# A change to a kernel

A Trainium2 kernel in raw Bass. Each change is traced through the code before it is run; then its result is given, and at the end why.

## The inputs

From the reference program:

~~~python
kernel_name = 'mk_adj_resnorm_d1_adj_r2_5a28fe'
_drawn_inputs = setup_inputs
def setup_inputs(seed: int=0):
    np.random.seed(seed)
    _w = jnp.asarray
    def _rec_inputs():
        import jax
        import jax.numpy as jnp
        _gk = jax.random.key(seed)
        x = 7.22e-05 + 1 * jax.random.normal(jax.random.fold_in(_gk, 1), (128, 128, 512), jnp.float32)
        _a = jax.random.bernoulli(jax.random.fold_in(_gk, 2), 0.125, (128, 128, 128))
        _a = jnp.logical_or(_a, jnp.swapaxes(_a, -1, -2))
        _a = jnp.logical_or(_a, jnp.eye(128, dtype=bool))
        _af = _a.astype(jnp.float32)
        _af = _af * jax.random.uniform(jax.random.fold_in(_gk, 3), (128, 128, 128), jnp.float32, 0.05, 4.42607)
        adj = _af
        return (x, adj)
    x, adj = _rec_inputs()
    def _L0_gnn_setup():
        import jax, jax.numpy as jnp
        import numpy as np
        NUM_HEADS = 16
        key = jax.random.key(seed)
        ks = jax.random.split(key, 7)
        B, N, D = (16, 256, 512)
        return {'x': jax.random.normal(ks[0], (B, N, D), dtype=jnp.float32), 'spatial_encoding': jax.random.normal(ks[1], (B, N, N), dtype=jnp.float32), 'edge_encoding': jax.random.normal(ks[2], (B, N, N), dtype=jnp.float32), 'Wq': jax.random.normal(ks[3], (D, D), dtype=jnp.float32) * D ** (-0.5), 'Wk': jax.random.normal(ks[4], (D, D), dtype=jnp.float32) * D ** (-0.5), 'Wv': jax.random.normal(ks[5], (D, D), dtype=jnp.float32) * D ** (-0.5), 'Wo': jax.random.normal(ks[6], (D, D), dtype=jnp.float32) * D ** (-0.5)}
    _L0_gnn_all = _L0_gnn_setup()
    _L0_gnn_in = {k: v for k, v in _L0_gnn_all.items() if k in ('Wq', 'Wk', 'Wv', 'Wo')}
    del _L0_gnn_all
    return {'x': x, 'adj': adj, 'L0_gnn_Wq': _L0_gnn_in['Wq'], 'L0_gnn_Wk': _L0_gnn_in['Wk'], 'L0_gnn_Wv': _L0_gnn_in['Wv'], 'L0_gnn_Wo': _L0_gnn_in['Wo']}
def setup_inputs(seed=0):
    import zlib
    import numpy as np
    out = dict(_drawn_inputs(seed))
    spreads = {}
    factors = {}
    for name, (base, spread) in spreads.items():
        noise = np.random.default_rng([zlib.crc32(name.encode()), seed]).standard_normal(out[name].shape)
        drawn = base * np.exp(spread * noise) if base else spread * noise
        out[name] = jnp.asarray(drawn.astype(out[name].dtype))
    for name, factor in factors.items():
        out[name] = (out[name] * factor).astype(out[name].dtype)
    return out
~~~

## The kernel

This version passes the check below. Parts that the changes do not touch are left out, as marked.

~~~python
from contextlib import ExitStack
import concourse.bass as bass
# ... lines 3 to 8 stand in the diff
P = 128
GRAPHS = 128
NODES = 128
D = 512
HEADS = 16
HD = D // HEADS
CH = D // P
TILES = CH
TH = HEADS // TILES
GG = 4
GROUPS = GRAPHS // GG
# ... lines 20 to 44 stand in the diff
    g, t = f // TILES, f % TILES
    if f < 0:
        plan, g = BEFORE, 0
    elif f == PHASES:
        plan = AFTER
    elif g == GROUPS - 1:
# ... lines 51 to 65 stand in the diff
def o_slot(g, tile):
# ... lines 67 to 79 stand in the diff
            return ctx.enter_context(nc.sbuf_tensor(name, shape, dt))
        def bank(name):
            return ctx.enter_context(nc.psum_tensor(name, [P, 512], F32))
        def sem(name):
            return ctx.enter_context(nc.semaphore(name))
# ... lines 85 to 88 left out
        xt_lo = sb("xt_lo", [P, PAIR, CH, 512], F32R)
        q_sb = sb("q_sb", [P, 2, 512])
        k_sb = sb("k_sb", [P, 2, 512])
        v_sb = sb("v_sb", [P, PAIR, GG, D])
        x_sb = sb("x_sb", [P, GG, D])
# ... lines 94 to 110 stand in the diff
        mean_var = sb("mean_var", [P, GG, 2])
        ln_tmp = sb("ln_tmp", [P, 7])
        rstd = sb("rstd", [P, GG])
        shift = sb("shift", [P, GG])
        last_mean_var = sb("last_mean_var", [P, GG, 2])
        two_tmp = sb("two_tmp", [P, 7, 2])
# ... lines 117 to 122 stand in the diff
        consts = sem("consts")
        CONSTS = 11
        w_loaded = {(kind, c): sem(f"w{kind}_loaded{c}") for kind in ORDER for c in range(CH)}
        w_hi_done = sem("w_hi_done")
        w_lo_done = sem("w_lo_done")
# ... lines 128 to 134 stand in the diff
        xt_hi_done = sem("xt_hi_done")
        xt0_lo_done = sem("xt0_lo_done")
        xt_lo_done = sem("xt_lo_done")
        made = {kind: sem(f"{kind}_made") for kind in "qkvo"}
        v_copied = sem("v_copied")
        q_copied = sem("q_copied")
# ... lines 141 to 152 stand in the diff
        normalised = sem("normalised")
        o_hi_done = sem("o_hi_done")
        o_lo_done = sem("o_lo_done")
        added = sem("added")
        stats_done = sem("stats_done")
        mean_done = sem("mean_done")
# ... lines 159 to 177 stand in the diff
        @block.sync
        def _(sp):
            def stage_w(kind, c):
                sp.dma_start(w_stage[kind][:, c], {"q": wq_d, "v": wv_d, "o": wo_d}[kind][:, c]
# ... lines 182 to 206 stand in the diff
                stage_w("q", c)
            for c in range(CH):
                stage_w("v", c)
            sp.dma_start(adj_sb[:, 0], adj_d[0]).then_inc(adj_loaded[0], 16)
            for c in range(CH):
# ... lines 212 to 239 stand in the diff
            pool.memset(ones, 1.0).then_inc(consts, 1)
            pool.memset(eps, EPS).then_inc(consts, 1)
# ... lines 242 to 247 left out
            pool.affine_select(out=ident[:, :], in_=ident[:, :], compare_op=ALU.not_equal, fill=1.0,
                               base=0, pattern=[[-1, P]], channel_multiplier=1).then_inc(consts, 1)
# ... lines 250 to 255 stand in the diff
                    pool.wait_ge(xt_hi_done, CH * g + c + 1)
                    rest(xt_lo[:, g % PAIR, c, :], xt_raw[:, c % 2, :], xt_hi[:, g % PAIR, c, :]).then_inc(xt_lo_done, 1)
            def ln(f, s):
                todo = slots(f)
# ... lines 260 to 263 left out
                ve, minus_mean, y, vy, vyy, half, left = (ln_tmp[:, c:c + 1] for c in range(7))
# ... lines 265 to 285 left out
            def ln_two(g, half, call):
# ... lines 287 to 304 left out
                pool.tensor_tensor(vyy, vy, y, ALU.mult).then_inc(pool_step, 1)
                own(5)
                pool.tensor_tensor(half_vyy, vyy, minus_half, ALU.mult).then_inc(pool_step, 1)
                own(6)
                pool.tensor_tensor(left, half_vyy, one_and_half, ALU.add).then_inc(pool_step, 1)
                own(7)
                pool.tensor_tensor(to_rstd[:, two], y, left, ALU.mult).then_inc(pool_step, 1)
                own(8)
                pool.tensor_tensor(to_shift[:, two], minus_mean, to_rstd[:, two], ALU.mult).then_inc(rstd_done, 2)
            for c in range(CH):
                pool.wait_ge(xt_hi_done, CH + c + 1)
                rest(xt_lo[:, 1, c, :], xt_stage[1, c], xt_hi[:, 1, c, :]).then_inc(xt_lo_done, 1)
            for c in range(CH):
# ... lines 318 to 329 stand in the diff
        @block.tensor
        def _(pe):
            def split_product(out, chunks, lhs_hi, lhs_lo, rhs_hi, rhs_lo, before=None, early=None):
                if before and early:
                    for c in range(chunks):
# ... lines 335 to 338 left out
                        last = pe.matmul(out, lhs_hi(c), rhs_lo(c), start=False, stop=(c == chunks - 1))
# ... lines 340 to 345 left out
                for c in range(chunks):
                    last = pe.matmul(out, lhs_hi(c), rhs_hi(c), start=False, stop=(c == chunks - 1))
                return last
# ... lines 349 to 365 stand in the diff
                out = product_bank(kind, g, index)[:, :]
                par = g % PAIR
                w, cols = WEIGHT[kind], slice(index * P, (index + 1) * P)
                if kind in "qk":
                    last = split_product(out, CH, lambda c: w_hi[:, w, c, cols], lambda c: w_lo[:, w, c, cols],
                                         lambda c: xt_hi[:, par, c, :], lambda c: xt_lo[:, par, c, :], before, early)
                elif kind == "v":
                    last = split_product(out, CH, lambda c: xt_hi[:, par, c, cols], lambda c: xt_lo[:, par, c, cols],
                                         lambda c: w_hi[:, w, c, :], lambda c: w_lo[:, w, c, :], before)
                else:
                    last = split_product(out, CH, lambda c: o_hi[:, o_slot(g, c), cols],
                                         lambda c: o_lo[:, o_slot(g, c), cols],
                                         lambda c: w_hi[:, w, c, :], lambda c: w_lo[:, w, c, :], before)
                last.then_inc(made[kind], 1)
            def first_product(kind, index):
                def early(c):
                    pe.wait_ge(xt_hi_done, c + 1)
                    pe.wait_ge(w_hi_done, c + 1)
                def before(c):
                    if kind == "k":
                        pe.wait_ge(xt0_lo_done, c + 1)
                    n = CH * ORDER.index(kind) + c + 1
# ... lines 388 to 405 stand in the diff
                pe.wait_ge(q_copied, f + 1)
                if f:
                    pe.wait_ge(biased, GG * f)
                slot = f % TILES % 2
                for i in range(GG):
                    nodes = slice(i * NODES, (i + 1) * NODES)
                    for h in range(TH):
                        rows = slice(HD * h, HD * (h + 1))
                        last = pe.matmul(ps_s[h][:, nodes], q_sb[rows, slot, nodes], k_sb[rows, slot, nodes],
                                         start=True, stop=True)
                last.then_inc(scores_done, 1)
            def values(f, quads, out):
# ... lines 418 to 431 stand in the diff
                    if g == 0:
                        pe.wait_ge(w_hi_done, 4 * CH)
                        pe.wait_ge(wo_lo_done, CH)
                    pe.wait_ge(o_lo_done, TILES * (g + 1))
                weight_product("o", g, index)
            def last_output(index, tiles):
                g = GROUPS - 1
                w, cols, out = WEIGHT["o"], slice(index * P, (index + 1) * P), product_bank("o", g, index)[:, :]
                for c in tiles:
                    hi, lo = o_hi[:, o_slot(g, c), cols], o_lo[:, o_slot(g, c), cols]
                    pe.matmul(out, lo, w_hi[:, w, c, :], start=(c == 0), stop=False)
                    pe.matmul(out, hi, w_lo[:, w, c, :], start=False, stop=False)
                    last = pe.matmul(out, hi, w_hi[:, w, c, :], start=False, stop=(c == TILES - 1))
                return last
            pe.wait_ge(consts, CONSTS)
            for n in range(9):
                pe.matmul(ps_s[0][:, 0:P], ident[:, :], ident[:, :], start=True, stop=True)
# ... lines 449 to 460 stand in the diff
                        continue
                    if kind == "v" and index == 0:
                        pe.wait_ge(xt_hi_done, CH * (g + 1))
                        pe.wait_ge(xt_lo_done, CH * g)
                    if kind == "o":
# ... lines 466 to 495 stand in the diff
        @block.scalar
        def _(act):
            def copy(out, in_, scale=1.0):
                return act.activation(out, in_, ACT.Copy, scale=scale)
            def take(f, s):
                todo = slots(f)
                if not -len(todo) <= s < len(todo) or todo[s][0] == "o":
                    return
                kind, g, index = todo[s]
                in_ = ps_w[USE[kind, g, index] % BANKS][:, :]
                act.wait_ge(made[kind], count(kind, g, index))
                if kind == "v":
                    copy(v_sb[:, g % PAIR, index, :], in_).then_inc(v_copied, 1)
                elif kind == "q":
                    copy(q_sb[:, index % 2, :], in_, SCALE).then_inc(q_copied, 1)
                else:
                    copy(k_sb[:, index % 2, :], in_).then_inc(k_copied, 1)
            def weight_hi(kind):
                for c in range(CH):
                    act.wait_ge(w_loaded[kind, c], 16)
                    copy(w_hi[:, WEIGHT[kind], c, :], w_stage[kind][:, c]).then_inc(w_hi_done, 1)
# ... lines 517 to 526 left out
            def normalise(f, s):
                todo = slots(f)
                if -len(todo) <= s < len(todo) and todo[s][0] == "o":
                    _, g, i = todo[s]
                    n = count("o", g, i)
                    if f == LAST:
                        n = GG * (GROUPS - 1)
                    act.wait_ge(rstd_done, n)
                    row = x_row(g, i)
                    act.activation(row, row, ACT.Identity, scale=rstd[:, i:i + 1],
                                   bias=shift[:, i:i + 1]).then_inc(normed, 1)
            def normalise_last(i):
                act.wait_ge(rstd_done, GG * (GROUPS - 1) + 2 * (i // 2) + 2)
                row = x_row(GROUPS - 1, i)
# ... lines 541 to 560 stand in the diff
                    act.wait_ge(made["o"], GG * (g - 1))
                act.wait_ge(values_done, f + 1)
                copy(o_hi[:, o_slot(g, t), :], ps_o[:, :]).then_inc(o_hi_done, 1)
            def values_hi_half(half):
                cols = slice(2 * P * half, 2 * P * (half + 1))
                bank = last_values_bank(half)
                act.wait_ge(made["o"], GG * (GROUPS - 2))
                act.wait_ge(values_done, PHASES + half)
                copy(o_hi[:, o_slot(GROUPS - 1, TILES - 1), cols], bank[:, cols]).then_inc(o_hi_done, 1)
            for c in range(CH):
                act.dma_start(w_stage["k"][:, c], wk_d[:, c]).then_inc(w_loaded["k", c], 16)
            for c in range(CH):
                staged_hi(0, c)
                act.wait_ge(w_loaded["k", c], 16)
                copy(w_hi[:, WEIGHT["k"], c, :], w_stage["k"][:, c]).then_inc(w_hi_done, 1)
            weight_hi("q")
            take(-1, 0)
            weight_hi("v")
            take(-1, 1)
# ... lines 580 to 626 stand in the diff
                normalise_last(i)
        @block.vector
        def _(dve):
            def rest(out, whole, hi):
                return dve.tensor_tensor(out, whole, hi.bitcast(F32), ALU.subtract)
            def weight_lo(kind, c):
                dve.wait_ge(w_hi_done, CH * ORDER.index(kind) + c + 1)
                w = WEIGHT[kind]
                rest(w_lo[:, w, c, :], w_stage[kind][:, c], w_hi[:, w, c, :]).then_inc(w_lo_done, 1)
            def double_adj(g):
                dve.wait_ge(adj_loaded[g % PAIR], 16 * (g // PAIR + 1))
                adj = adj_sb[:, g % PAIR].rearrange("p a b -> p (a b)")
                dve.tensor_scalar(adj, adj, 2.0, None, ALU.mult).then_inc(adj_done, 1)
            def values_lo(f):
                g, t = f // TILES, f % TILES
                slot = o_slot(g, t)
                dve.wait_ge(o_hi_done, f + 1)
                rest(o_lo[:, slot, :], ps_o[:, :], o_hi[:, slot, :]).then_inc(o_lo_done, 1)
            def values_lo_half(half):
                cols = slice(2 * P * half, 2 * P * (half + 1))
                bank = last_values_bank(half)
                slot = o_slot(GROUPS - 1, TILES - 1)
                dve.wait_ge(o_hi_done, PHASES + half)
                rest(o_lo[:, slot, cols], bank[:, cols], o_hi[:, slot, cols]).then_inc(o_lo_done, 1)
            def add(f, s):
                todo = slots(f)
                if not -len(todo) <= s < len(todo) or todo[s][0] != "o":
                    return
# ... lines 655 to 664 stand in the diff
                todo = slots(f)
                if not -len(todo) <= s < len(todo) or todo[s][0] != "o":
                    return
                kind, g, i = todo[s]
                n = count(kind, g, i)
                dve.wait_ge(added, n)
                if n > 2:
                    dve.wait_ge(mean_done, n - 2)
                dve.bn_stats(ln_stats[:, i % 2], x_row(g, i)).then_inc(stats_done, 1)
                dve.wait_ge(stats_done, n)
                dve.bn_aggr((last_mean_var if g == GROUPS - 1 else mean_var)[:, i, :], ln_stats[:, i % 2]).then_inc(mean_done, 1)
            def bias(f):
                g = f // TILES
                dve.wait_ge(scores_done, f + 1)
# ... lines 679 to 685 stand in the diff
                            out=neg_a[:, i, h, :], in0=ps_s[h][:, i * NODES:(i + 1) * NODES],
# ... lines 687 to 709 stand in the diff
                if f:
# ... lines 711 to 730 stand in the diff
                weight_lo("k", c)
            for c in range(CH):
                weight_lo("q", c)
            for c in range(CH):
# ... lines 735 to 784 stand in the diff
            for half in range(2):
                for i in (2 * half, 2 * half + 1):
                    add(PHASES, i)
                    moments(PHASES, i)
def kernel(x, adj, L0_gnn_Wq, L0_gnn_Wk, L0_gnn_Wv, L0_gnn_Wo):
# ... lines 790 to 793 left out
    def turned(w):
        return np.ascontiguousarray(np.asarray(w).T.reshape(CH, P, D).transpose(1, 0, 2))
    xg = x.reshape(GROUPS, GG, NODES, D)
    arrays = {
# ... lines 798 to 801 left out
        "wk": turned(L0_gnn_Wk),
        "wv": turned(L0_gnn_Wv),
        "wo": turned(L0_gnn_Wo),
    }
# ... lines 806 to 812 stand in the diff
~~~

## The check

Each version is built for the chip and then run in the instruction-level simulator with its race detector on. The run must end, and the outputs must be finite and agree with the reference within bounds. A version can fail by a data race, a semaphore race, a deadlock, NaN or inf, wrong values, a read of memory that it has not written, or a refusal by the build. The simulator fills memory that was never written with NaN and refuses most reads of bytes that still belong to an earlier tile.

## Change 1, to the kernel above

~~~diff
--- before.py
+++ after.py
@@ -3,6 +3,8 @@
 from concourse import mybir
 F32 = mybir.dt.float32
 F32R = mybir.dt.float32r
+U8 = mybir.dt.uint8
+I32 = mybir.dt.int32
 ALU = mybir.AluOpType
 ACT = mybir.ActivationFunctionType
 AX = mybir.AxisListType
@@ -20,25 +22,28 @@
 PHASES = GROUPS * TILES
 PAIR = 2
 BANKS = 3
+BLOCK = 32
+BLOCKS = NODES // BLOCK
 SCALE = float(D) ** -0.5
 EPS = 1e-5
 BIG = 3.0e38
 INF = float("inf")
 ORDER = "kqvo"
 WEIGHT = {"q": 0, "k": 1, "v": 2, "o": 3}
-PLAN = [[("k", 1, 0), ("q", 1, 0), ("v", 0, 1), ("v", 1, 1)],
-        [("k", 2, 0), ("q", 2, 0), ("o", 0, -1), ("o", 1, -1)],
-        [("k", 3, 0), ("q", 3, 0), ("o", 2, -1), ("o", 3, -1)],
-        [("k", 0, 1), ("q", 0, 1), ("v", 2, 1), ("v", 3, 1)]]
-FIRST_PLAN = [[("q", 1, 0), ("v", 0, 0), ("v", 1, 0), ("v", 2, 0), ("v", 3, 0)],
-              [("k", 2, 0), ("q", 2, 0), ("v", 0, 1)],
+PLAN = [[("k", 1, 0), ("q", 1, 0), ("v", 3, 0), ("o", 3, -2)],
+        [("k", 2, 0), ("q", 2, 0), ("v", 0, 1), ("o", 0, -1)],
+        [("k", 3, 0), ("q", 3, 0), ("v", 1, 1), ("o", 1, -1)],
+        [("k", 0, 1), ("q", 0, 1), ("v", 2, 1), ("o", 2, -1)]]
+FIRST_PLAN = [[("q", 1, 0), ("v", 0, 0), ("v", 1, 0), ("v", 2, 0)],
+              [("k", 2, 0), ("q", 2, 0), ("v", 3, 0), ("v", 0, 1)],
               [("k", 3, 0), ("q", 3, 0), ("v", 1, 1)],
-              [("k", 0, 1), ("q", 0, 1), ("v", 2, 1), ("v", 3, 1)]]
-LAST_PLAN = [[("k", 1, 0), ("q", 1, 0), ("k", 2, 0)],
-             [("q", 2, 0), ("k", 3, 0), ("o", 0, -1)],
-             [("q", 3, 0), ("o", 1, -1)],
+              [("k", 0, 1), ("q", 0, 1), ("v", 2, 1)]]
+LAST_PLAN = [PLAN[0],
+             [("k", 2, 0), ("q", 2, 0), ("o", 0, -1)],
+             [("k", 3, 0), ("q", 3, 0), ("o", 1, -1)],
              [("o", 2, -1), ("o", 3, -1)]]
 BEFORE = [("k", 0, 0), ("q", 0, 0), ("k", 1, 0)]
+O_LAG = GG + 1
 LAST = PHASES - 1
 AFTER = [("o", 0, -1), ("o", 1, -1), ("o", 2, -1), ("o", 3, -1)]
 def slots(f):
@@ -51,15 +56,11 @@
         plan = LAST_PLAN[t]
     else:
         plan = PLAN[t] if g else FIRST_PLAN[t]
-    return [(kind, g + ahead, index) for kind, index, ahead in plan]
+    return [(kind, g + ahead, index) for kind, index, ahead in plan if g + ahead >= 0]
 def count(kind, g, index):
     return GG * g + index + 1
 def bank_uses():
-    uses = list(slots(-1))
-    for f in range(PHASES):
-        if f:
-            uses += [("t", f - 1, i) for i in range(0 if f == LAST else 1, GG)]
-        uses += slots(f)
+    uses = [use for f in range(-1, PHASES) for use in slots(f)]
     return uses + [use for use in slots(PHASES) if use[2] != 1]
 USES = bank_uses()
 USE = {use: u for u, use in enumerate(USES)}
@@ -67,13 +68,16 @@
     return tile + TILES * (g % PAIR)
 def window_chunk(f):
     g, t = f // TILES, f % TILES
-    chunk = {3: (g + 2, 1), 0: (g + 1, 3)}.get(t)
-    return chunk if chunk and 2 <= chunk[0] < GROUPS and f < PHASES else None
+    chunk = {3: (g + 2, 1), 0: (g + 1, 2), 1: (g + 1, 3)}.get(t)
+    return chunk if chunk and 2 <= chunk[0] < GROUPS else None
 def late_chunk(f):
     g, t = f // TILES, f % TILES
-    chunk = {2: (g + 2, 0), 3: (g + 2, 2)}.get(t)
-    return chunk if chunk and 2 <= chunk[0] < GROUPS and f < PHASES else None
-def build(nc, xt_d, x_d, adj_d, wq_d, wk_d, wv_d, wo_d, out_d):
+    return (g + 2, 0) if t == 2 and g + 2 < GROUPS else None
+def loaded_chunk(f):
+    g, t = f // TILES, f % TILES
+    chunk = {1: (g + 2, 0), 2: (g + 2, 1), 3: (g + 2, 2), 0: (g + 1, 3)}[t]
+    return chunk if 2 <= chunk[0] < GROUPS else None
+def build(nc, xt_d, x_d, adj_d, wq_d, wk_d, wv_d, wo_d, out_d, blocks_d):
     ctx = ExitStack()
     with ctx:
         def sb(name, shape, dt=F32):
@@ -94,17 +98,21 @@
         adj_sb = sb("adj_sb", [P, PAIR, GG, NODES])
         neg_a = sb("neg_a", [P, GG, TH, NODES])
         e_sb = sb("e_sb", [P, GG, TH, NODES])
-        e_t = sb("e_t", [P, GG, TH, NODES])
+        e_b = sb("e_b", [P, GG * TH * NODES])
+        e_t = sb("e_t", [P, GG * TH * NODES])
         o_hi = sb("o_hi", [P, PAIR * TILES, 512], F32R)
         o_lo = sb("o_lo", [P, PAIR * TILES, 512], F32R)
         ident = sb("ident", [P, P])
         constants = sb("constants", [P, 5])
         ones, eps, minus_half, one_and_half, minus_one = (constants[:, c:c + 1] for c in range(5))
         neg_max = sb("neg_max", [P, GG, TH])
-        neg_min = sb("neg_min", [P, GG, TH])
+        is_zero = sb("is_zero", [P, 2 * TH * NODES // 4], I32)
+        folded_once = sb("folded_once", [P, 2 * TH, 16], I32)
+        folded_twice = sb("folded_twice", [P, 2 * TH, 8], I32)
+        folded = sb("folded", [P, 2, 2 * TH, 4], I32)
+        all_zero = sb("all_zero", [P, 2, 2 * TH])
         sums = sb("sums", [P, GG, TH])
         recip = sb("recip", [P, GG, TH])
-        abs_max = sb("abs_max", [P, GG, TH])
         nonzero = sb("nonzero", [P, GG, TH])
         r_inv = sb("r_inv", [P, GG, TH])
         ln_stats = sb("ln_stats", [P, 2, 6])
@@ -117,6 +125,10 @@
         two_constants = sb("two_constants", [P, 4, 2])
         last_rstd = sb("last_rstd", [P, GG])
         last_shift = sb("last_shift", [P, GG])
+        blocks = e_b[:, :].rearrange("p (m b r j) -> p m r b j", m=2, b=BLOCKS, r=2 * TH)
+        blocks_half = e_b[:, :].rearrange("p (m b c) -> p m b c", m=2, b=BLOCKS)
+        t_blocks = e_t[:, :].rearrange("p (a m i h j) -> p a m i h j", a=BLOCKS, m=2, i=2, h=TH)
+        t_plain = e_t[:, :].rearrange("p (i h n) -> p i h n", i=GG, h=TH)
         ps_w = [bank(f"ps_w{n}") for n in range(BANKS)]
         ps_s = [bank(f"ps_s{h}") for h in range(TH)]
         ps_o = bank("ps_o")
@@ -128,7 +140,7 @@
         wo_lo_done = sem("wo_lo_done")
         xt_staged = {(g, c): sem(f"xt_staged{g}{c}") for g in range(PAIR) for c in range(CH)}
         xt_loaded = [sem(f"xt_loaded{n}") for n in range(2)]
-        x_loaded = sem("x_loaded")
+        x_loaded = [sem(f"x_loaded{i}") for i in range(GG)]
         last_x_loaded = sem("last_x_loaded")
         adj_loaded = [sem(f"adj_loaded{n}") for n in range(PAIR)]
         adj_done = sem("adj_done")
@@ -141,12 +153,16 @@
         k_copied = sem("k_copied")
         scores_done = sem("scores_done")
         biased = sem("biased")
+        zero_step = sem("zero_step")
+        folded_done = sem("folded_done")
         min_done = sem("min_done")
         exp_done = sem("exp_done")
+        transposed = sem("transposed")
+        saved = [sem(f"saved{half}") for half in range(2)]
+        moved = sem("moved")
         turned = sem("turned")
         turned_copied = sem("turned_copied")
         values_done = sem("values_done")
-        abs_done = sem("abs_done")
         nonzero_done = sem("nonzero_done")
         recip_done = sem("recip_done")
         r_done = sem("r_done")
@@ -159,19 +175,17 @@
         pool_step = sem("pool_step")
         rstd_done = sem("rstd_done")
         normed = sem("normed")
-        stored = sem("stored")
+        stored = [sem(f"stored{i}") for i in range(GG)]
         w_stage = {"k": v_sb[:, 1], "q": e_sb[:, :].rearrange("p a b c -> p a (b c)"),
                    "v": v_sb[:, 0], "o": x_sb[:, :, :]}
-        xt_stage = {(g, c): buffer[:, c].rearrange("p a b -> p (a b)")
-                    for g, buffer in ((0, neg_a), (1, e_t)) for c in range(CH)}
+        xt_stage = {(0, c): neg_a[:, c].rearrange("p a b -> p (a b)") for c in range(CH)}
+        xt_stage |= {(1, c): e_t[:, 512 * c:512 * (c + 1)] for c in range(CH)}
         def x_row(g, i):
             return v_sb[:, 1 - g % PAIR, i, :] if g == GROUPS - 1 else x_sb[:, i, :]
         def product_bank(kind, g, index):
             return ps_s[0] if (kind, g, index) == ("o", GROUPS - 1, 1) else ps_w[USE[kind, g, index] % BANKS]
-        def turned_bank(f, i):
-            if f == LAST:
-                return ps_s[(1, 2, 3, 1)[i]]
-            return ps_w[USE["t", f, i] % BANKS] if ("t", f, i) in USE else ps_o
+        def turned_bank(i):
+            return ps_s[(1, 2, 3, 1)[i]]
         def last_values_bank(half):
             return ps_s[2] if half else ps_o
         block = ctx.enter_context(nc.Block())
@@ -182,25 +196,46 @@
                              ).then_inc(w_loaded[kind, c], 16)
             def stage_chunk(g, c):
                 sp.dma_start(xt_stage[g, c], xt_d[g, c]).then_inc(xt_staged[g, c], 16)
-            def load_chunk(g, c):
-                if g >= GROUPS:
+            def load_chunk(chunk):
+                if chunk is None:
                     return
+                g, c = chunk
                 if g > 2 or c >= 2:
                     before = CH * g + c - 2
                     sp.wait_ge(xt_hi_done, before + 1)
                     sp.wait_ge(xt_lo_done, before + 1 - CH)
                 sp.dma_start(xt_raw[:, c % 2, :], xt_d[g, c]).then_inc(xt_loaded[c % 2], 16)
-            def store(g, i):
-                if g >= 0:
-                    sp.wait_ge(normed, count("o", g, i))
-                    sp.dma_start(out_d[g, :, i, :], x_row(g, i)).then_inc(stored, 16)
-            def load_x(g):
-                if g == 0:
+            def store(n):
+                g, i = n // GG, n % GG
+                if n >= 0:
+                    sp.wait_ge(normed, n + 1)
+                    sp.dma_start(out_d[g, :, i, :], x_row(g, i)).then_inc(stored[i], 16)
+            def load_x(n):
+                g, i = n // GG, n % GG
+                if n < 0 or g == GROUPS - 1:
+                    return
+                if n == 0:
                     sp.wait_ge(w_hi_done, 4 * CH)
                     sp.wait_ge(wo_lo_done, CH)
+                if g:
+                    sp.wait_ge(stored[i], 16 * g)
+                sp.dma_start(x_sb[:, i, :], x_d[g, :, i, :]).then_inc(x_loaded[i], 16)
+            def save_blocks(f, half):
+                sp.wait_ge(transposed, 2 * f + half + 1)
+                sp.dma_start(blocks_d[f % 2, :, :, half], blocks_half[:, half]
+                             ).then_inc(saved[half], 16)
+            def move_blocks(f):
+                for half in range(2):
+                    sp.wait_ge(saved[half], 16 * (f + 1))
+                if f:
+                    sp.wait_ge(values_done, f)
                 else:
-                    sp.wait_ge(stored, 16 * GG * g)
-                sp.dma_start(x_sb[:, :, :], x_d[g]).then_inc(x_loaded, 16)
+                    sp.wait_ge(xt_lo_done, CH)
+                for b in range(BLOCKS):
+                    rows = slice(BLOCK * b, BLOCK * (b + 1))
+                    sp.dma_start(e_t[rows, :].rearrange("p (a c) -> p a c", a=BLOCKS),
+                                 blocks_d[f % 2, :, b].rearrange("(a j) m c -> j a (m c)", a=BLOCKS)
+                                 ).then_inc(moved, 16)
             for c in range(CH):
                 stage_chunk(0, c)
             for c in range(CH):
@@ -212,28 +247,28 @@
                 stage_chunk(1, c)
             for c in range(CH):
                 stage_w("o", c)
-            for g in range(GROUPS):
-                store(g - 2, 3)
-                if g + 1 < GROUPS:
+            for f in range(PHASES):
+                g, t = f // TILES, f % TILES
+                if f:
+                    save_blocks(f - 1, 1)
+                store(f - O_LAG - 2)
+                load_x(f - GG)
+                load_chunk(loaded_chunk(f))
+                if t == 0 and g + 1 < GROUPS:
                     if g:
-                        sp.wait_ge(biased, GG * TILES * g)
+                        sp.wait_ge(biased, GG * f)
                     sp.dma_start(adj_sb[:, (g + 1) % PAIR], adj_d[g + 1]).then_inc(adj_loaded[(g + 1) % PAIR], 16)
-                if g:
-                    load_x(g - 1)
-                load_chunk(g + 2, 0)
-                load_chunk(g + 2, 1)
-                if g == GROUPS - 1:
-                    sp.wait_ge(values_done, GG * g)
-                    sp.dma_start(v_sb[:, 1 - g % PAIR], x_d[g]).then_inc(last_x_loaded, 16)
-                store(g - 1, 0)
-                store(g - 1, 1)
-                load_chunk(g + 2, 2)
-                store(g - 1, 2)
-                load_chunk(g + 2, 3)
-            store(GROUPS - 2, 3)
+                if f:
+                    move_blocks(f - 1)
+                if f == LAST - 1:
+                    sp.wait_ge(values_done, GG * (GROUPS - 1))
+                    sp.dma_start(v_sb[:, 1 - (GROUPS - 1) % PAIR], x_d[GROUPS - 1]).then_inc(last_x_loaded, 16)
+                if f < LAST:
+                    save_blocks(f, 0)
+            for n in range(LAST - O_LAG - 1, GRAPHS):
+                store(n)
             for i in range(GG):
-                store(GROUPS - 1, i)
-            sp.wait_ge(stored, 16 * GRAPHS)
+                sp.wait_ge(stored[i], 16 * GROUPS)
         @block.gpsimd
         def _(pool):
             pool.memset(ident[:, :], 0.0).then_inc(consts, 1)
@@ -250,6 +285,24 @@
             pool.wait_ge(consts, CONSTS)
             def rest(out, whole, hi):
                 return pool.tensor_tensor(out, whole, hi.bitcast(F32), ALU.subtract)
+            def zeros(f, half):
+                n = 2 * f + half
+                rows = neg_a[:, 2 * half:2 * half + 2].rearrange("p i h n -> p (i h n)")
+                pool.wait_ge(biased, GG * f + 2 * half + 2)
+                if n:
+                    pool.wait_ge(folded_done, n)
+                pool.tensor_scalar(is_zero[:, :].bitcast(U8), rows, 0.0, None, ALU.is_equal).then_inc(zero_step, 1)
+                words = is_zero[:, :].rearrange("p (r c) -> p r c", r=2 * TH)
+                pool.wait_ge(zero_step, 3 * n + 1)
+                pool.tensor_tensor(folded_once[:, :, :], words[:, :, 0:16], words[:, :, 16:32], ALU.add).then_inc(zero_step, 1)
+                pool.wait_ge(zero_step, 3 * n + 2)
+                pool.tensor_tensor(folded_twice[:, :, :], folded_once[:, :, 0:8], folded_once[:, :, 8:16],
+                                   ALU.add).then_inc(zero_step, 1)
+                if f:
+                    pool.wait_ge(min_done, n - 1)
+                pool.wait_ge(zero_step, 3 * n + 3)
+                pool.tensor_tensor(folded[:, half], folded_twice[:, :, 0:4], folded_twice[:, :, 4:8],
+                                   ALU.add).then_inc(folded_done, 1)
             def chunk_lo(chunk):
                 if chunk:
                     g, c = chunk
@@ -318,12 +371,12 @@
                 pool.wait_ge(w_hi_done, 3 * CH + c + 1)
                 rest(w_lo[:, WEIGHT["o"], c, :], w_stage["o"][:, c], w_hi[:, WEIGHT["o"], c, :]).then_inc(wo_lo_done, 1)
             for f in range(PHASES):
+                chunk_lo(window_chunk(f))
+                zeros(f, 0)
+                zeros(f, 1)
                 if f:
                     ln(f - 1, -1)
-                chunk_lo(window_chunk(f))
                 chunk_lo(late_chunk(f))
-                if f < LAST:
-                    ln(f, -2)
             ln_two(GROUPS - 2, 1, GG * (GROUPS - 2) + 2)
             ln_two(GROUPS - 1, 0, GG * (GROUPS - 2) + 3)
             ln_two(GROUPS - 1, 1, GG * (GROUPS - 2) + 4)
@@ -349,17 +402,8 @@
             def wait_bank(u):
                 if u >= BANKS:
                     kind, g, index = USES[u - BANKS]
-                    n = count(kind, g, index)
-                    if kind == "t":
-                        pe.wait_ge(turned_copied, n)
-                    elif kind == "k":
-                        pe.wait_ge(k_copied, n)
-                    elif kind == "q":
-                        pe.wait_ge(q_copied, n)
-                    elif kind == "v":
-                        pe.wait_ge(v_copied, n)
-                    else:
-                        pe.wait_ge(added, n)
+                    free = {"k": k_copied, "q": q_copied, "v": v_copied, "o": added}[kind]
+                    pe.wait_ge(free, count(kind, g, index))
             def weight_product(kind, g, index, before=None, early=None):
                 u = USE[kind, g, index]
                 wait_bank(u)
@@ -388,18 +432,13 @@
                     pe.wait_ge(w_hi_done, n)
                     pe.wait_ge(w_lo_done, n)
                 weight_product(kind, 0, index, before if index == 0 else None, early if kind == "k" else None)
-            def turn(f, i):
-                if f == LAST:
-                    pe.wait_ge(biased, GG * PHASES)
-                    if i == GG - 1:
-                        pe.wait_ge(turned_copied, count("t", f, 0))
-                elif ("t", f, i) in USE:
-                    wait_bank(USE["t", f, i])
-                elif f:
-                    pe.wait_ge(o_lo_done, f)
-                pe.wait_ge(normalised, count("t", f, i))
+            def turn(i):
+                pe.wait_ge(biased, GG * PHASES)
+                if i == GG - 1:
+                    pe.wait_ge(turned_copied, 1)
+                pe.wait_ge(normalised, 2 * LAST + i // 2 + 1)
                 for h in range(TH):
-                    last = pe.transpose(turned_bank(f, i)[:, h * P:(h + 1) * P], e_sb[:, i, h, :], ident[:, :])
+                    last = pe.transpose(turned_bank(i)[:, h * P:(h + 1) * P], e_sb[:, i, h, :], ident[:, :])
                 last.then_inc(turned, 1)
             def scores(f):
                 pe.wait_ge(k_copied, f + 1)
@@ -418,14 +457,18 @@
                 g, t = f // TILES, f % TILES
                 if t == 0:
                     pe.wait_ge(v_copied, GG * (g + 1))
-                if f >= LAST - 1:
+                if f:
                     pe.wait_ge(o_lo_done, f)
+                if f < LAST:
+                    pe.wait_ge(moved, 16 * BLOCKS * (f + 1))
                 for i in quads:
-                    pe.wait_ge(turned_copied, count("t", f, i))
+                    if f == LAST:
+                        pe.wait_ge(turned_copied, i + 1)
                     for h in range(TH):
                         cols = slice((TH * t + h) * HD, (TH * t + h + 1) * HD)
+                        weights = t_plain[:, i, h, :] if f == LAST else t_blocks[:, :, i // 2, i % 2, h, :]
                         last = pe.matmul(out[HD * h:HD * (h + 1), i * P:(i + 1) * P],
-                                         v_sb[:, g % PAIR, i, cols], e_t[:, i, h, :], start=True, stop=True)
+                                         v_sb[:, g % PAIR, i, cols], weights, start=True, stop=True)
                 last.then_inc(values_done, 1)
             def output(g, index):
                 if index == 0:
@@ -449,12 +492,9 @@
             for kind, _, index in slots(-1):
                 first_product(kind, index)
             for f in range(LAST):
-                if f:
-                    for i in range(GG):
-                        turn(f - 1, i)
+                if f > 1:
+                    values(f - 2, range(GG), ps_o)
                 scores(f)
-                if f:
-                    values(f - 1, range(GG), ps_o)
                 for kind, g, index in slots(f):
                     if g == 0 and kind == "v":
                         first_product(kind, index)
@@ -466,30 +506,35 @@
                         output(g, index)
                     else:
                         weight_product(kind, g, index)
+            values(LAST - 2, range(GG), ps_o)
             scores(LAST)
-            for i in range(GG):
-                turn(LAST - 1, i)
-            values(LAST - 1, range(GG), ps_o)
             for _, g, index in slots(LAST):
                 output(g, index)
-            early, late = range(TILES - 1), (TILES - 1,)
+            older, third, late = range(TILES - 2), (TILES - 2,), (TILES - 1,)
+            pe.wait_ge(o_lo_done, LAST - 1)
+            wait_bank(USE["o", GROUPS - 1, 0])
+            last_output(0, older)
+            pe.wait_ge(biased, GG * PHASES)
+            last_output(1, older)
+            wait_bank(USE["o", GROUPS - 1, 2])
+            last_output(2, older)
+            values(LAST - 1, range(GG), ps_o)
+            turn(0)
+            turn(1)
+            wait_bank(USE["o", GROUPS - 1, 3])
+            last_output(3, older)
             pe.wait_ge(o_lo_done, LAST)
-            wait_bank(USE["o", GROUPS - 1, 0])
-            last_output(0, early)
-            turn(LAST, 0)
-            turn(LAST, 1)
-            last_output(1, early)
+            last_output(0, third)
+            last_output(1, third)
             values(LAST, (0, 1), last_values_bank(0))
-            turn(LAST, 2)
-            turn(LAST, 3)
-            wait_bank(USE["o", GROUPS - 1, 2])
-            last_output(2, early)
+            turn(2)
+            turn(3)
+            last_output(2, third)
+            last_output(3, third)
             pe.wait_ge(o_lo_done, PHASES)
             last_output(0, late).then_inc(made["o"], 1)
             last_output(1, late).then_inc(made["o"], 1)
             values(LAST, (2, 3), last_values_bank(1))
-            wait_bank(USE["o", GROUPS - 1, 3])
-            last_output(3, early)
             pe.wait_ge(o_lo_done, PHASES + 1)
             last_output(2, late).then_inc(made["o"], 1)
             last_output(3, late).then_inc(made["o"], 1)
@@ -541,20 +586,17 @@
                 act.activation(row, row, ACT.Identity, scale=last_rstd[:, i:i + 1],
                                bias=last_shift[:, i:i + 1]).then_inc(normed, 1)
             def exps(f, i):
-                if f:
-                    act.wait_ge(turned, count("t", f - 1, i))
+                if f and i % 2 == 0:
+                    act.wait_ge(transposed, 2 * (f - 1) + i // 2 + 1)
                 act.wait_ge(biased, count("t", f, i))
                 for h in range(TH):
                     last = act.activation(e_sb[:, i, h, :], neg_a[:, i, h, :], ACT.Exp, scale=-1.0,
                                           bias=neg_max[:, i, h:h + 1], accum_out=sums[:, i, h:h + 1])
                 last.then_inc(exp_done, 1)
-            def turned_out(f, i):
-                if f:
-                    act.wait_ge(values_done, f)
-                else:
-                    act.wait_ge(xt_lo_done, CH)
-                act.wait_ge(turned, count("t", f, i))
-                copy(e_t[:, i].rearrange("p a b -> p (a b)"), turned_bank(f, i)[:, :]).then_inc(turned_copied, 1)
+            def turned_out(i):
+                act.wait_ge(values_done, LAST)
+                act.wait_ge(turned, i + 1)
+                copy(t_plain[:, i].rearrange("p a b -> p (a b)"), turned_bank(i)[:, :]).then_inc(turned_copied, 1)
             def values_hi(f):
                 g, t = f // TILES, f % TILES
                 if g > 1:
@@ -580,47 +622,30 @@
             for c in range(CH):
                 staged_hi(1, c)
             take(-1, 2)
-            for f in range(LAST):
-                n = len(slots(f))
-                if f:
-                    take(f - 1, -1)
-                    for i in range(GG):
-                        turned_out(f - 1, i)
-                    normalise(f - 1, -2)
+            for f in range(PHASES):
+                if f > 1:
+                    values_hi(f - 2)
                 chunk_hi(window_chunk(f))
                 if f == 0:
                     act.wait_ge(w_lo_done, 2 * CH)
                 for i in range(GG):
                     exps(f, i)
-                    if f == 0:
-                        take(f, i)
-                    elif i == 1 and n > 1:
-                        take(f, 0)
-                    elif i == 3 and n > 2:
-                        take(f, 1)
-                if f:
-                    values_hi(f - 1)
+                    if i % 2:
+                        take(f, i // 2)
+                if f == 0:
+                    weight_hi("o")
+                else:
                     normalise(f - 1, -1)
                 chunk_hi(late_chunk(f))
-                if f == 0:
-                    weight_hi("o")
-                    for s in range(GG, n - 1):
-                        take(f, s)
-                elif n > 3:
-                    take(f, n - 2)
-            for i in range(GG):
-                turned_out(LAST - 1, i)
-            exps(LAST, 0)
+                for s in range(2, len(slots(f))):
+                    take(f, s)
             values_hi(LAST - 1)
-            for i in range(1, GG):
-                exps(LAST, i)
-            turned_out(LAST, 0)
-            turned_out(LAST, 1)
+            turned_out(0)
+            turned_out(1)
             values_hi_half(0)
-            turned_out(LAST, 2)
-            turned_out(LAST, 3)
+            turned_out(2)
+            turned_out(3)
             values_hi_half(1)
-            normalise(LAST - 1, 1)
             normalise(LAST, 0)
             normalise(LAST, 1)
             for i in range(GG):
@@ -655,10 +680,10 @@
                 kind, g, i = todo[s]
                 n = count(kind, g, i)
                 row = x_row(g, i)
-                if i == 0 and g == GROUPS - 1:
+                if g < GROUPS - 1:
+                    dve.wait_ge(x_loaded[i], 16 * (g + 1))
+                elif i == 0:
                     dve.wait_ge(last_x_loaded, 16)
-                elif i == 0:
-                    dve.wait_ge(x_loaded, 16 * (g + 1))
                 dve.wait_ge(made["o"], n)
                 dve.tensor_tensor(row, product_bank(kind, g, i)[:, :], row, ALU.add).then_inc(added, 1)
             def moments(f, s):
@@ -679,7 +704,7 @@
                 dve.wait_ge(adj_done, g + 1)
                 if f:
                     dve.wait_ge(exp_done, GG * f)
-                    dve.wait_ge(abs_done, f)
+                    dve.wait_ge(folded_done, 2 * f)
                 for i in range(GG):
                     for h in range(TH):
                         last = dve.tensor_tensor_reduce(
@@ -687,23 +712,18 @@
                             in1=adj_sb[:, g % PAIR, i, :], scale=-1.0, scalar=INF, op0=ALU.add, op1=ALU.min,
                             accum_out=neg_max[:, i, h:h + 1])
                     last.then_inc(biased, 1)
-            def any_nonzero(quads, n):
-                a, b = quads
-                dve.wait_ge(biased, GG * min(n + 1, PHASES))
-                dve.tensor_reduce(neg_min[:, a:b].rearrange("p a b -> p (a b)"),
-                                  neg_a[:, a:b].rearrange("p a b c -> p (a b) c"), AX.X, ALU.max).then_inc(min_done, 1)
-            def abs_largest(quads, n):
-                a, b = quads
-                f = min(n, LAST)
+            def any_nonzero(f, half):
+                n = 2 * f + half
+                two = slice(2 * half, 2 * half + 2)
                 if n:
                     dve.wait_ge(nonzero_done, n)
+                dve.wait_ge(folded_done, n + 1)
+                dve.tensor_reduce(all_zero[:, half], folded[:, half].bitcast(U8), AX.X, ALU.add).then_inc(min_done, 1)
+                if f:
+                    dve.wait_ge(r_done, n - 1)
                 dve.wait_ge(min_done, n + 1)
-                dve.scalar_tensor_tensor(out=abs_max[:, a:b], in0=neg_max[:, a:b], scalar=-1.0, in1=neg_min[:, a:b],
-                                         op0=ALU.mult, op1=ALU.max).then_inc(abs_done, 1)
-                if f:
-                    dve.wait_ge(r_done, 2 * f)
-                dve.wait_ge(abs_done, n + 1)
-                dve.tensor_scalar(nonzero[:, a:b], abs_max[:, a:b], 0.0, None, ALU.is_gt).then_inc(nonzero_done, 1)
+                dve.tensor_scalar(nonzero[:, two].rearrange("p i h -> p (i h)"), all_zero[:, half], float(NODES), None,
+                                  ALU.not_equal).then_inc(nonzero_done, 1)
             def reciprocals(f, half):
                 n = 2 * f + half
                 two = slice(2 * half, 2 * half + 2)
@@ -711,20 +731,28 @@
                     dve.wait_ge(r_done, n - 1)
                 dve.wait_ge(exp_done, GG * f + 2 * half + 2)
                 dve.reciprocal(recip[:, two], sums[:, two]).then_inc(recip_done, 1)
-            def normalise(f, half, nonzeros):
+            def normalise(f, half):
                 n = 2 * f + half
                 two = slice(2 * half, 2 * half + 2)
                 if f:
-                    dve.wait_ge(normalised, GG * (f - 1) + 2 * half + 2)
+                    dve.wait_ge(normalised, 2 * (f - 1) + half + 1)
                 dve.wait_ge(recip_done, n + 1)
-                dve.wait_ge(nonzero_done, nonzeros)
+                dve.wait_ge(nonzero_done, n + 1)
                 dve.scalar_tensor_tensor(out=r_inv[:, two], in0=recip[:, two], scalar=0.0, in1=nonzero[:, two],
                                          op0=ALU.max, op1=ALU.mult).then_inc(r_done, 1)
                 dve.wait_ge(r_done, n + 1)
-                for i in range(2 * half, 2 * half + 2):
-                    dve.scalar_tensor_tensor(out=e_sb[:, i], in0=e_sb[:, i], scalar=BIG,
-                                             in1=r_inv[:, i].unsqueeze(2).to_broadcast([P, TH, NODES]),
-                                             op0=ALU.min, op1=ALU.mult).then_inc(normalised, 1)
+                dve.scalar_tensor_tensor(out=e_sb[:, two].rearrange("p i h n -> p (i h) n"),
+                                         in0=e_sb[:, two].rearrange("p i h n -> p (i h) n"), scalar=BIG,
+                                         in1=r_inv[:, two].rearrange("p i h -> p (i h)").unsqueeze(2
+                                         ).to_broadcast([P, 2 * TH, NODES]),
+                                         op0=ALU.min, op1=ALU.mult).then_inc(normalised, 1)
+            def turn_blocks(f, half):
+                if f:
+                    dve.wait_ge(saved[half], 16 * f)
+                dve.wait_ge(normalised, 2 * f + half + 1)
+                dve.transpose(blocks[:, half],
+                              e_sb[:, 2 * half:2 * half + 2].rearrange("p i h (b j) -> p (i h) b j", b=BLOCKS)
+                              ).then_inc(transposed, 1)
             for c in range(CH):
                 dve.wait_ge(xt_hi_done, c + 1)
                 rest(xt_lo[:, 0, c, :], xt_stage[0, c], xt_hi[:, 0, c, :]).then_inc(xt0_lo_done, 1)
@@ -735,50 +763,26 @@
                 weight_lo("v", c)
             double_adj(0)
             dve.wait_ge(xt0_lo_done, CH)
-            every = (0, GG)
-            for f in range(LAST - 1):
+            for f in range(PHASES):
                 if f:
                     add(f - 1, -1)
+                bias(f)
+                if f:
                     moments(f - 1, -1)
-                if f % TILES == TILES - 1 and f + 1 < PHASES:
+                if f > 1:
+                    values_lo(f - 2)
+                if f % TILES == TILES - 1 and f < LAST:
                     double_adj(f // TILES + 1)
-                bias(f)
-                any_nonzero(every, f)
-                reciprocals(f, 0)
-                abs_largest(every, f)
-                normalise(f, 0, f + 1)
-                reciprocals(f, 1)
-                normalise(f, 1, f + 1)
-                if f:
-                    values_lo(f - 1)
-                add(f, -2)
-                moments(f, -2)
-            f = LAST - 1
-            add(f - 1, -1)
-            moments(f - 1, -1)
-            bias(f)
-            any_nonzero(every, f)
-            add(f, 1)
-            reciprocals(f, 0)
-            abs_largest(every, f)
-            normalise(f, 0, f + 1)
-            reciprocals(f, 1)
-            normalise(f, 1, f + 1)
-            values_lo(f - 1)
-            bias(LAST)
-            values_lo(f)
-            any_nonzero((0, 2), LAST)
-            reciprocals(LAST, 0)
-            abs_largest((0, 2), LAST)
-            normalise(LAST, 0, PHASES)
-            any_nonzero((2, 4), PHASES)
-            reciprocals(LAST, 1)
-            abs_largest((2, 4), PHASES)
-            normalise(LAST, 1, PHASES + 1)
+                for half in range(2):
+                    any_nonzero(f, half)
+                    reciprocals(f, half)
+                    normalise(f, half)
+                    if f < LAST:
+                        turn_blocks(f, half)
+            values_lo(LAST - 1)
             add(LAST, 0)
             add(LAST, 1)
             values_lo_half(0)
-            moments(f, 1)
             moments(LAST, 0)
             values_lo_half(1)
             moments(LAST, 1)
@@ -806,7 +810,8 @@
     nc = bacc.Bacc("TRN2", target_bir_lowering=False, num_devices=1)
     aps = [nc.dram_tensor(name, a.shape, F32, kind="ExternalInput").ap() for name, a in arrays.items()]
     out = nc.dram_tensor("out", [GROUPS, NODES, GG, D], F32, kind="ExternalOutput").ap()
-    build(nc, *aps, out)
+    blocks = nc.dram_tensor("blocks", [2, P, BLOCKS, 2, 2 * TH * BLOCK], F32, kind="Internal").ap()
+    build(nc, *aps, out, blocks)
     r = run_bass_kernel_spmd(nc, [arrays], core_ids=[0])
     got = r.results[0]["out"]
     return np.ascontiguousarray(got.transpose(0, 2, 1, 3)).reshape(GRAPHS, NODES, D)
~~~

### Trace

1. The hunks, in order.
- Types `U8` and `I32`; `BLOCK`, `BLOCKS`; new `PLAN`, `FIRST_PLAN`, `LAST_PLAN`; `O_LAG = 5`.
- `slots` filters negative groups, and `bank_uses` drops the "t" uses, so the `ps_w` rotation changes.
- `window_chunk`, `late_chunk` and `loaded_chunk` are rescheduled; `build` takes a DRAM `blocks_d`.
- SBUF: `e_b`, flat `e_t`, `is_zero`, the three `folded*` buffers and `all_zero` arrive; `neg_min` and `abs_max` go.
- Semaphores: per-row `x_loaded` and `stored`; `zero_step`, `folded_done`, `transposed`, `saved`, `moved`.
- SP: a phase loop with `save_blocks` and `move_blocks`. Pool: `zeros`.
- PE: `values(f-2)` replaces the transposes; the tail is rewritten around `older`, `third`, `late`.
- ACT: a phase loop and a new tail. DVE: `any_nonzero`, merged `normalise`, `turn_blocks`, new tail. The host adds `blocks`.

2. Space. The declarations of `w_hi` and `w_lo` are left out; their indices imply 32768 bytes each. Weights 65536, `xt_hi`/`xt_lo` 32768, `xt_raw` 4096, q and k 8192, v 16384, x 8192, adj 4096, the four 8 KiB buffers 32768, `o_hi`/`o_lo` 32768: 204800. Then ident 512, `is_zero` 1024, folds 512+256+256, `all_zero` 64: 207424. The small ones add about 650, giving about 208100. The Trainium skill's SBUF page gives about 208 KiB usable, 212992 bytes. It fits on that reading.

3. Does the block transpose give the right layout? The DVE works on 32×32 blocks, so `blocks` holds at partition 32a+j, block b, row r, element k the value e[32a+k, r, 32b+j]. `save_blocks` keeps (b, m, c) with c = 256. `move_blocks` sends `"(a j) m c -> j a (m c)"` to partitions 32b..32b+31, so `e_t[32b+j, a, m, r, k]` is e[32a+k, r, 32b+j]. `t_blocks[:, :, m, i, h, :]` is [128, 4, 32], 128 columns in node order. Dim 0 alone carries partitions on the SBUF side. The layout closes.

4. Zero counting. `is_zero` as bytes holds 1024 flags, 32 words per row. The folds 32→16→8→4 words give bytes of at most 8, so no carry crosses a byte. The GPSIMD page of the Trainium skill says an all-int32 add there is exact. The reduction of 16 bytes reaches 128 only for an all-zero row, and `not_equal` 128.0 yields the flag. `folded[:, half]` is reused after `min_done >= n-1`, which is the reduction of n-2. Closed.

5. DRAM and `e_t` reuse. Save f overwrites `blocks_d[f % 2]`, last read by move f-2. Save f needs `transposed` from phase f, hence `scores(f)`, which PE issues after `values(f-2)` and its wait `moved >= 64*(f-1)`. At f=2 that is 64, move 0 complete. Move f waits `values_done >= f`, and values f-1 had waited for 64*f, so two moves never share `moved` in flight. `saved[half]` is held by `dve.wait_ge(saved[half], 16 * f)` before the next block transpose. For f=0, `xt_lo_done >= 4` frees the staging in `e_t`. These close.

6. `e_sb`: ACT waits `transposed >= 2(f-1)+i//2+1` at even i, that is 2f-1 and 2f, each after the half's read. `neg_a`: `bias(f)` waits `exp_done >= 4f` and `folded_done >= 2f`, which cover both readers.

7. Chunks. Loads go (2,0) at f=1, (2,1) at 2, (2,2) at 3, (2,3) at 4; consumption is at f=2, 3, 4, 5. A middle trip f=40 loads (11,3), waiting for (11,1), processed at f=39. `v(0, g+1)` comes at t=1, the phase in which chunk 3 is processed at its start. The definition of `chunk_hi` is left out, so its overwrite wait cannot be judged.

8. Output rows. Output n, up to 122, is made in phase n+5. At f=40 SP stores 33 (normed in phase 39) and loads x row 36, which waits for store 32. At f=127 it loads row 123, the last of group 30. The final stores run 121..127. These counts agree.

9. Steady banks. In a full phase k frees on the previous q, q on the previous v, v on the previous o, and o on the same phase's k. ACT takes k and q during the exps, and DVE does `add(f-1, -1)` first in phase f. No cycle appears in the main loop: `values_hi(f-2)` and `values_lo(f-2)` need only `values(f-2)`, which begins PE's phase f.

10. Bank uses at the end. `slots(126)` is k3, q3, o(1,30); `slots(127)` is o(2,30), o(3,30); `slots(128)` without index 1 gives o(0,31), o(2,31), o(3,31). Counting back three: o(0,31) waits on o(1,30), o(2,31) on o(2,30), o(3,31) on o(3,30).

11. PE tail. After `scores(LAST)` and the two outputs of group 30 it waits `o_lo_done >= 126`, met by `values_lo(125)` in DVE's phase 127. `wait_bank(USE["o", 31, 0])` needs `added >= 122`. Then comes `biased >= 512`, `last_output(1, older)`, and `wait_bank(USE["o", GROUPS - 1, 2])`, which is `pe.wait_ge(added, 123)`, since `count("o", 30, 2)` = 123. Only afterwards does PE issue `values(LAST - 1, range(GG), ps_o)`.

12. How many adds has DVE done by then? In the loop only `add(f - 1, -1)` runs. Its slots with an o are 5 to 126, one each, so 122 adds. The 123rd is `add(LAST, 0)`, after the loop and after `values_lo(LAST - 1)`.

13. Can `values_lo(126)` pass first? It runs `dve.wait_ge(o_hi_done, 127)`. The 127th increment is from ACT `values_hi(LAST - 1)`, behind `act.wait_ge(values_done, 127)`. PE has issued values 0..124 in its loop and 125 after it, 126 in total. The 127th is `values(126)`, behind the wait for `added >= 123`. No other engine increments `added`, `values_done` or `o_hi_done`. The cycle is PE → DVE add → `values_lo(126)` → ACT `values_hi(126)` → PE.

14. Does DVE reach that point? Its half loops at f=127 need the exps of 127, which depend on `scores(127)` and `transposed` of 126, all ahead of PE's blocked wait. So all three engines arrive and stop. Pool then stands at `ln_two`, and SP at a later store.

15. Weighing. No data race or value fault was found earlier. Operand shapes at the builder, such as the [128, 4, 32] moving operand against a [32, 128] output and the 4-D DVE transpose, are a small risk of refusal that the Trainium skill does not settle. The cycle in the tail holds on every schedule, because each queue meets its waits in program order. The forecast is a deadlock in the last phase, with `added` stuck at 122.

Verdict before the run: it deadlocks (chance of passing: 3 in 100).

### Result

The version deadlocked.

~~~text
DeadlockException: Deadlock detected!
simulate(): machine quiescent with 27 timeline(s) still parked — deadlock:
  core 0 I-18964: parked on SemWait { wait: SyncWait { sync_type: semaphore, id: 167, ant_name: Some("added"), wait_mode: sem_ge_imm, wait_value: Some(123), wait_reg: None }, receive_overhead_ns: 29 }
  core 0 I-23592: parked on SemWait { wait: SyncWait { sync_type: semaphore, id: 160, ant_name: Some("values_done"), wait_mode: sem_ge_imm, wait_value: Some(127), wait_reg: None }, receive_overhead_ns: 8 }
  core 0 I-2380: parked on SemWait { wait: SyncWait { sync_type: semaphore, id: 172, ant_name: Some("normed"), wait_mode: sem_ge_imm, wait_value: Some(123), wait_reg: None }, receive_overhead_ns: 0 }
  core 0 I-32100: parked on SemWait { wait: SyncWait { sync_type: semaphore, id: 165, ant_name: Some("o_hi_done"), wait_mode: sem_ge_imm, wait_value: Some(127), wait_reg: None }, receive_overhead_ns: 7 }
[cut]
~~~

## Trying a fix

Steps 11 to 13 found this cycle. The message parks `added` at 123, and `values_done` and `o_hi_done` at 127; `normed` at 123 is SP's `store(122)`, starved behind them. The repair must issue `values(LAST - 1, ...)` before PE waits for a post-loop add.

~~~diff
--- before.py
+++ after.py
@@ -517,7 +517,7 @@
             pe.wait_ge(biased, GG * PHASES)
             last_output(1, older)
+            values(LAST - 1, range(GG), ps_o)
             wait_bank(USE["o", GROUPS - 1, 2])
             last_output(2, older)
-            values(LAST - 1, range(GG), ps_o)
             turn(0)
             turn(1)
~~~

`values(126)` needs `o_lo_done` 126 and `moved` 8128, both due without the 123rd add. It raises `values_done` to 127, so `values_hi`, `values_lo` and then both adds of `slots(LAST)` proceed; the bank waits for 123 and 124 follow. No count, bank or buffer changes. Later tail waits, traced to `values_done` 129 and `made["o"]` 128, close. The remaining risk is a race or wrong value in the unexecuted tail, or in left-out `ln_two` lines. Chance of passing: 87 in 100.

The patched version passed the check.

The run confirms that the tail completes once `values(LAST - 1, range(GG), ps_o)` precedes the wait for the 123rd add; the patched version was not run on a chip. The swap cures the fault. It gives up only the chance to run `last_output(2, older)` ahead of that product. The try's word "must" was too strict, for the repair need not be on PE. DVE is another place to mend: the adds of `slots(LAST)` could stand before `values_lo(LAST - 1)`, since their products are issued earlier.

## Why change 1 failed

The deciding rule comes from the code: each queue meets its waits in program order, so a wait must not stand ahead of work on which its own increment depends. The old kernel had the same DVE order, but PE issued `values(LAST - 1, range(GG), ps_o)` before any `last_output`. A chip would hang too: the debugging page of the Trainium skill names unsatisfiable semaphore waits as a cause of hangs.

The trace in hindsight. One clause is too strong: step 9 says that `values_hi(f-2)` needs only `values(f-2)`, but from group 2 on it also waits on `made["o"]` for `GG * (g - 1)`. That wait closes no cycle in the main loop, since the last of those outputs is made in phase 4g, before `values(f-2)` is issued. Steps 11 to 13 hold and decided it.

Step 2 rested on the left-out declarations of `w_hi` and `w_lo`, and step 7 left the unseen overwrite wait of `chunk_hi` open. The run got past the build and the patched version passed, so step 15's doubt about refused operands is settled for builder and simulator, and so is the space doubt. The `chunk_hi` wait is settled only as far as the race detector sees.

To carry over. When a change puts a wait ahead of other work in the same queue, count the increments that the signalling engine can make before it itself needs that work, and follow the chain through every queue between them. A PSUM bank wait ahead of a product is one case.
